# A change to a kernel

A Trainium2 kernel in Tile. Each change is traced through the code before it is run; then its result is given, and at the end why.

## The inputs

From the reference program:

~~~python
kernel_name = 'mk_xattn_ffn_d2_seqx_r8_ca89b7'
~~~

The reference program's inputs, by name, type and shape:

~~~text
x: float32 [64, 128, 128]
fside_BxSxS_0: float32 [64, 128, 128]
ctx_1024: float32 [64, 120, 128]
L0_xattn_Wq: float32 [128, 128]
L0_xattn_bq: float32 [128]
L0_xattn_Wk: float32 [128, 128]
L0_xattn_bk: float32 [128]
L0_xattn_Wv: float32 [128, 128]
L0_xattn_bv: float32 [128]
L0_xattn_Wp: float32 [128, 128]
L0_xattn_bp: float32 [128]
L0_ffn_wqkv: float32 [24, 128]
L0_ffn_w1: float32 [8, 704, 128]
L0_ffn_w2: float32 [8, 128, 352]
L1_xattn_W_q: float32 [128, 128]
L1_xattn_b_q: float32 [128]
L1_xattn_W_k: float32 [128, 128]
L1_xattn_b_k: float32 [128]
L1_xattn_W_v: float32 [128, 128]
L1_xattn_b_v: float32 [128]
L1_xattn_W_o: float32 [128, 128]
L1_xattn_b_o: float32 [128]
L1_ffn_Wg: float32 [8, 128]
L1_ffn_bg: float32 [8]
L1_ffn_W1: float32 [8, 64, 128]
L1_ffn_W2: float32 [8, 128, 64]
~~~

## The kernel

This version passes the check below. Parts that the changes do not touch are left out, as marked.

~~~python
from contextlib import ExitStack
import concourse.bass as bass
import concourse.tile as tile
from concourse import mybir
from concourse.masks import make_identity
from concourse._compat import with_exitstack
F32 = mybir.dt.float32
I32 = mybir.dt.int32
AF = mybir.ActivationFunctionType
ALU = mybir.AluOpType
AX = mybir.AxisListType
PSUM = bass.MemoryType.PSUM
ET = mybir.EngineType
ORDERED = {ET.PE, ET.Activation, ET.DVE, ET.Pool}
B = 64
GB = 4
NG = B // GB
S = 128
D = 128
H = 16
HD = 8
NV = 2
NS = 4
KF = 128
KC = 120
E = 8
ROW = D + E
F = 352
NF = 3
TT = 256
CAP = B * S + TT
NTL = (2 * B * S + E * (TT - 1)) // TT
GA = 10
NA = (2 * GA * GB * S - E * (TT - 1)) // TT
R = 64
EPS = 1e-5
SCALE = HD ** -0.5
BIG = 3.0e38
@with_exitstack
def transformer_kernel(ctx, tc, a, out):
    nc = tc.nc
    const = ctx.enter_context(tc.tile_pool(name="const", bufs=1))
    resid = ctx.enter_context(tc.tile_pool(name="resid", bufs=1))
    xg = []
    for g in range(NG):
        t = resid.tile([S, GB, D], F32, name=f"x_{g}", tag=f"x_{g}")
        xg.append(t)
    def load_x(g):
        nc.sync.dma_start(
            xg[g], a["x"][g * GB : (g + 1) * GB].rearrange("b p d -> p b d")
        )
    for g in range(4):
        load_x(g)
    ident = const.tile([128, 128], F32, name="ident")
    make_identity(nc, ident)
    power = const.tile([128, 1], F32, name="power")
    nc.vector.memset(power, -0.5)
    def load_const(name, shape, src):
        t = const.tile(shape, F32, name=f"c_{name}", tag=f"c_{name}")
        nc.sync.dma_start(t, src)
        return t
    def load_row(name, n):
        return load_const(name, [128, n], a[name].partition_broadcast(128))
    def attention_weights(p):
        return dict(
            wq=load_const(p + "wq", [D, NV, 128], a[p + "wq"]),
            wk=load_const(p + "wk", [D, NV, 128], a[p + "wk"]),
            wv=load_const(p + "wv", [D, D], a[p + "wv"]),
            wo=load_const(p + "wo", [D, D], a[p + "wo"]),
            bq=load_const(p + "bq", [128, NS], a[p + "bq"]),
            bk=load_const(p + "bk", [128, NV], a[p + "bk"]),
            bv=load_row(p + "bv", D),
            bo=load_row(p + "bo", D),
        )
    hmask = load_const("hmask", [128, 2], a["hmask"])
    l0 = attention_weights("a0_")
    stat = ctx.enter_context(tc.tile_pool(name="stat", bufs=4))
    rows = ctx.enter_context(tc.tile_pool(name="rows", bufs=2))
    class Norm:
        def __init__(self, n):
            self.mv = const.tile([S, B, 2], F32, name=f"mv_{n}", tag=f"mv_{n}")
            self.rstd = const.tile([S, B], F32, name=f"rstd_{n}", tag=f"rstd_{n}")
            self.n = n
            self.halves = {}
        def stats(self, b):
            if self.n < 2:
                if b % GB == 0:
                    self.halves[b // GB] = stat.tile(
                        [S, GB, 6], F32, name=f"st{self.n}", tag=f"st{self.n}", bufs=3
                    )
                nc.vector.bn_stats(self.halves[b // GB][:, b % GB, :], xg[b // GB][:, b % GB, :])
                return
            st = stat.tile([S, 6], F32, name="st", tag="st")
            nc.vector.bn_stats(st, xg[b // GB][:, b % GB, :])
            nc.vector.bn_aggr(self.mv[:, b, :], st)
        def put_together(self, g):
            st = self.halves[g]
            part = slice(g * GB, g * GB + GB)
            m, r = self.mv[:, part, 0], self.rstd[:, part]
            d = stat.tile([S, 2, GB], F32, name="d", tag="d")
# ... lines 101 to 110 left out
        def roots(self, b0, b1):
            if self.n < 2:
                for g in range(b0 // GB, b1 // GB):
                    self.put_together(g)
                return
            r = self.rstd[:, b0:b1]
            nc.gpsimd.tensor_scalar(r, self.mv[:, b0:b1, 1], EPS, 1.0, ALU.add, ALU.mult)
            nc.gpsimd.tensor_tensor(r, r, power.to_broadcast([S, b1 - b0]), ALU.pow)
            nc.gpsimd.tensor_scalar(
                self.mv[:, b0:b1, 0], self.mv[:, b0:b1, 0], -1.0, 1.0, ALU.mult, ALU.mult
            )
        def normed(self, g, pool=rows, bufs=1, width=D, xn=None, js=range(GB)):
            if xn is None:
                xn = pool.tile([S, GB, width], F32, name="xn", tag="xn", bufs=bufs)
            for j in js:
                b = g * GB + j
                nc.gpsimd.tensor_scalar(
                    xn[:, j, :D], xg[g][:, j, :], self.mv[:, b, 0:1], self.rstd[:, b : b + 1],
                    ALU.add, ALU.mult,
                )
            return xn
        def turned(self, made, pt, dst):
            for j in range(GB):
                nc.tensor.transpose(pt[:, j * S : (j + 1) * S], made[:, j, :D], ident)
            nc.scalar.copy(dst, pt)
    norms = [Norm(n) for n in range(4)]
    keep = ctx.enter_context(tc.tile_pool(name="keep", bufs=1))
    K2, VS, NM = [], [], []
    for s in range(2):
        k = keep.tile([128, NV, GB, KF + KC], F32, name=f"k2_{s}", tag=f"k2_{s}")
        K2.append(k)
        v = keep.tile([KF, GB, H // 2, 2, 32], F32, name=f"v_{s}", tag=f"v_{s}")
# ... lines 143 to 146 left out
        m = keep.tile([S, 2, 128], F32, name=f"nm_{s}", tag=f"nm_{s}")
        nc.gpsimd.memset(m, 0.0)
        NM.append(m)
    def keys_of(w, src, g, v, n0, pk):
        nc.tensor.matmul(
            pk[:, : GB * n0], lhsT=w["wk"][:, v, :],
            rhs=src.rearrange("d b k -> d (b k)"), start=True, stop=True,
        )
        nc.scalar.activation(
            K2[g % 2][:, v, :, 0:n0], pk[:, : GB * n0].rearrange("p (b k) -> p b k", b=GB),
            AF.Identity, bias=w["bk"][:, v : v + 1],
        )
# ... lines 159 to 172 left out
    def attention(layer, w, norm, first, aside):
        chunks = [(0, KF), (KF, KC)] if first else [(0, KC)]
        nc_ = len(chunks)
        nk = sum(n for _, n in chunks)
        n0 = chunks[0][1]
        with ExitStack() as es:
            work = es.enter_context(tc.tile_pool(name=f"work{layer}", bufs=2))
            banks = es.enter_context(tc.tile_pool(name=f"banks{layer}", bufs=8, space=PSUM))
            k2 = [t[:, :, :, :nk] for t in K2]
            vs = [[cv[0][:n0]] for cv in VS]
            if first:
                for s in range(2):
                    v = work.tile([128, GB, H // 2, 2, 32], F32, name="vc", tag="vc")
                    vs[s].append(v[:KC])
            nm = NM
            src, q4s, xnTs, ps_, pavs, pts, ots, normed = {}, {}, {}, {}, {}, {}, {}, {}
            def loads(g):
                n = KF if first else KC
                t = work.tile([D, GB, n], F32, name="kvT", tag="kvT")
                nc.sync.dma_start(t, a["fsideT" if first else "ctxT"][:, g * GB : (g + 1) * GB, :])
                src[g] = t
            def context(g):
                if first:
                    s = g % 2
                    for v in range(NV):
                        nc.sync.dma_start(
                            k2[s][:, v, :, KF:], a["ctx_k"][:, v, g * GB : (g + 1) * GB, :]
                        )
                    nc.sync.dma_start(
                        vs[s][1].rearrange("k b h i w -> k b (h i w)"),
                        a["ctx_v"][:, g * GB : (g + 1) * GB, :],
                    )
            def mtile():
                return banks.tile([128, 512], F32, name="bank", tag="bank")
            def prep_x(g):
                xnT = work.tile([D, GB * S], F32, name="xnT", tag="xnT", bufs=1)
                norm.turned(normed.pop(g), mtile(), xnT)
                xnTs[g] = xnT
                q4s[g] = work.tile([128, GB, NS, S], F32, name="q4", tag="q4", bufs=3)
            def prep_q(g, v):
                pq = mtile()
                nc.tensor.matmul(pq, lhsT=w["wq"][:, v, :], rhs=xnTs[g], start=True, stop=True)
                for i in range(2):
                    s = 2 * v + i
                    nc.scalar.activation(
                        q4s[g][:, :, s, :], pq.rearrange("p (b q) -> p b q", b=GB),
                        AF.Identity, bias=w["bq"][:, s : s + 1], scale=hmask[:, i : i + 1],
                    )
            def prep_k(g, v):
                keys_of(w, src[g], g, v, n0, mtile())
            def prep_v(g):
                values_of(w, src[g], g, n0, mtile())
            def prep_batch(j):
                if j == 0:
                    xnT = work.tile([D, GB * S], F32, name="xnT", tag="xnT", bufs=1)
                    xnTs[0] = xnT
                    q4s[0] = work.tile([128, GB, NS, S], F32, name="q4", tag="q4", bufs=3)
                made = aside.normed(j)
                cols = slice(j * S, (j + 1) * S)
                pt = mtile()
                nc.tensor.transpose(pt[:, :S], made[:, j, :D], ident)
                nc.scalar.copy(xnTs[0][:, cols], pt[:, :S])
                pq = mtile()
                for v in range(NV):
                    nc.tensor.matmul(
                        pq[:, v * S : (v + 1) * S], lhsT=w["wq"][:, v, :], rhs=xnTs[0][:, cols],
                        start=True, stop=True,
                    )
                for v in range(NV):
                    for i in range(2):
                        t = 2 * v + i
                        nc.scalar.activation(
                            q4s[0][:, j, t, :], pq[:, v * S : (v + 1) * S],
                            AF.Identity, bias=w["bq"][:, t : t + 1], scale=hmask[:, i : i + 1],
                        )
            def prep(it, half):
                g, j = it // GB + 1, it % GB
                if not first:
                    if g == 1:
                        if (j, half) == (2, 1):
                            prep_v(1)
                        elif j == 1:
                            prep_k(1, half)
                    elif g < NG:
                        pieces = (
                            (), (lambda: prep_k(g, 0), lambda: prep_k(g, 1)),
                            (lambda: prep_v(g), lambda: prep_x(g)),
                            (lambda: prep_q(g, 0), lambda: prep_q(g, 1)),
                        )[j]
                        if half < len(pieces):
                            pieces[half]()
                    return
                if it == half == 0:
                    norm_of(1)
                    prep_x(1)
                if (j, half) == (3, 1):
                    if g + 1 < NG:
                        prep_x(g + 1)
                elif g >= NG:
                    return
                elif half == 0 and j < 2:
                    prep_q(g, j)
                elif (j, half) == (1, 1):
                    prep_k(g, 0)
                elif (j, half) == (2, 1):
                    prep_v(g)
                elif (j, half) == (3, 0):
                    prep_k(g, 1)
            def max_bank(b, ra, v):
                g, j = divmod(b, GB)
                r = slice(32 * ra, 32 * ra + 32)
                slots = range(2 * v, 2 * v + 2) if first else range(NS)
                pa = mtile()[:, : len(slots) * nk].rearrange("q (s k) -> q s k", k=nk)
                def mm(u, s):
                    nc.tensor.matmul(
                        pa[:, u, :], lhsT=q4s[g][r, j, s, :], rhs=k2[g % 2][r, s // 2, j, :],
                        start=True, stop=True,
                    )
                half = len(slots) // 2
                parts = [
                    lambda p=p: [mm(u, s) for u, s in enumerate(slots) if u // half == p]
                    for p in range(2)
                ]
                def reduce():
                    nc.vector.tensor_reduce(
                        nm[b % 2][:, :, 32 * ra + 16 + v : 32 * ra + 18].rearrange("q i v -> q v i")[
                            :, : len(slots) // 2
                        ],
                        pa.rearrange("q (v i) k -> q v i k", i=2), AX.X, ALU.max, negate=True,
                    )
                return parts, reduce
            def score_bank(b, ra, c):
                g, j = divmod(b, GB)
                k0, n = chunks[c]
                r = slice(32 * ra, 32 * ra + 32)
                pb = mtile()
                def mm(v):
                    nc.tensor.matmul(
                        pb[:n, v * 256 : (v + 1) * 256],
                        lhsT=k2[g % 2][r, v, j, k0 : k0 + n],
                        rhs=q4s[g][r, j, 2 * v : 2 * v + 2, :].rearrange("p s q -> p (s q)"),
                        start=True, stop=True,
                    )
                def exp():
                    nc.scalar.activation(ps_[b][:n, c, ra, :], pb[:n], AF.Exp, scale=SCALE)
                return [lambda: mm(0), lambda: mm(1)], exp
            def round_(ba, bc, rnd):
                one, two = ((0, 2), (1, 3)) if rnd % 2 == 0 else ((1, 3), (0, 2))
                left = [max_bank(ba, ra, rnd // 2) for ra in one] if ba is not None else []
                right = [score_bank(bc, ra, rnd // 2) for ra in two] if bc is not None else []
                banks = [x for pair in zip(left, right) for x in pair] if left and right else left + right
                for u in range(2):
                    for parts, _ in banks:
                        parts[u]()
                for _, after_ in banks:
                    after_()
            def shift(b):
                g, j = divmod(b, GB)
                pm = mtile()[:, : 2 * S]
                for i in range(2):
                    nc.tensor.transpose(pm[:, i * S : (i + 1) * S], nm[b % 2][:, i, :], ident)
                q = q4s[g][:, j, :, :].rearrange("p (v i) q -> p v (i q)", i=2)
                nc.vector.tensor_tensor(
                    q, q, pm.unsqueeze(1).to_broadcast([128, NV, 2 * S]), ALU.add
                )
            def values(b, v):
                g, j = divmod(b, GB)
                if v == 0:
                    pavs[b] = mtile()
                pav = pavs[b]
                p = ps_[b]
                for i in range(2):
                    for c, (_, n) in enumerate(chunks):
                        for ra in range(4):
                            nc.tensor.matmul(
                                pav[32 * ra : 32 * ra + 32, v * S : (v + 1) * S],
                                lhsT=vs[g % 2][c][:, j, 4 * v + ra, i, :],
                                rhs=p[:n, c, ra, (2 * v + i) * S : (2 * v + i + 1) * S],
                                start=(i == 0 and c == 0), stop=(i == 1 and c == nc_ - 1),
                            )
            def out1(b):
                ov = rows.tile([128, NV * S], F32, name="ov", tag="ov")
                nc.scalar.copy(ov, pavs.pop(b)[:, : NV * S])
                ots[b] = ov
            def out2(b):
                ov = ots.pop(b)
                pt = mtile()
                for v in range(NV):
                    nc.tensor.transpose(pt[:, v * 128 : (v + 1) * 128], ov[:, v * S : (v + 1) * S], ident)
                pt = pt[:, : NV * 128].rearrange("q (h w) -> q h w", w=16)
                rs = stat.tile([S, H], F32, name="rs", tag="rs")
                nc.vector.reciprocal(rs, pt[:, :, HD])
                o = rows.tile([S, H, HD], F32, name="o", tag="o")
                nc.vector.tensor_tensor(
                    o, pt[:, :, 0:HD], rs.unsqueeze(2).to_broadcast([S, H, HD]), ALU.mult
                )
                pts[b] = o
            def out3(b):
                pt = mtile()
                nc.tensor.transpose(pt[:, :S], pts.pop(b).rearrange("q h d -> q (h d)"), ident)
                oT = rows.tile([D, S], F32, name="oT", tag="oT")
                nc.scalar.copy(oT, pt[:, :S])
                oTs[b] = oT
            def out4(b):
                po = mtile()
                nc.tensor.matmul(po[:, :D], lhsT=oTs.pop(b), rhs=w["wo"], start=True, stop=True)
                pos_[b] = po
            def out5(b):
                xr = xg[b // GB][:, b % GB, :]
                nc.vector.tensor_tensor(xr, xr, pos_.pop(b)[:, :D], ALU.add)
                aside.made(b)
            def norm_of(g):
                if g < NG:
                    normed[g] = norm.normed(g)
                    nc.gpsimd.tensor_tensor(
                        xg[g], xg[g], w["bo"].unsqueeze(1).to_broadcast([S, GB, D]), ALU.add
                    )
            if first:
                loads(0)
                context(0)
                yield
                norm_of(0)
                prep_k(0, 0)
                prep_k(0, 1)
                prep_v(0)
                prep_x(0)
                prep_q(0, 0)
                prep_q(0, 1)
            else:
                prep_batch(0)
            loads(1)
            oTs, pos_ = {}, {}
            for it in range(B + (4 if first else 5)):
                def on(back, *steps):
                    b = it - back
                    if 0 <= b < B:
                        for f in steps:
                            f(b)
                def rounds(*which):
                    ba = it if it < B else None
                    bc = it - 2 if 0 <= it - 2 < B else None
                    for r in which:
                        if ba is not None or bc is not None:
                            round_(ba, bc, r)
                if first and it % GB == 2:
                    norm_of(it // GB + 2)
                if 2 <= it <= B + 1:
                    ps_[it - 2] = work.tile([128, nc_, 4, 512], F32, name="p", tag="p")
                on(3, lambda b: values(b, 0), lambda b: values(b, 1), out1)
                if it % GB == 0 and 0 < it // GB + 1 < NG:
                    if it:
                        loads(it // GB + 1)
                if it % GB == 2 and it // GB + 1 < NG:
                    context(it // GB + 1)
                rounds(0, 1)
                if first:
                    on(3, out2)
                    on(4, out4, out5)
                    on(1, shift)
                    aside.ahead(it)
                    prep(it, 0)
                    aside.call(it, mtile)
                    rounds(2, 3)
                    on(3, out3)
                    prep(it, 1)
                    aside.call(it, mtile)
                    aside.end(it, work, mtile)
                else:
                    if it < GB - 1:
                        prep_batch(it + 1)
                    prep(it, 0)
                    on(4, out3)
                    on(3, out2)
                    on(5, out4)
                    prep(it, 1)
                    on(1, shift)
                    on(5, out5)
                    aside.ahead(it)
                    if it == GB - 1 or it > GB and it % GB == 1:
                        norm_of(it // GB + 1)
                    if it == 1:
                        nc.gpsimd.tensor_tensor(
                            xg[0], xg[0], w["bo"].unsqueeze(1).to_broadcast([S, GB, D]), ALU.add
                        )
                    if it == GB - 1:
                        prep_x(1)
                        prep_q(1, 0)
                        prep_q(1, 1)
                    aside.fetch_for(it)
                    aside.call(it, mtile)
                    aside.call(it, mtile)
                ps_.pop(it - 3, None)
                yield
            aside.rest(mtile)
    QM = 2 * GB
    order = const.tile([128, E], F32, name="order")
    for e in range(E):
        nc.vector.memset(order[:, e : e + 1], float(E - e))
    class Router:
        def __init__(self, pool, layer, norm, nlog, wr, logits, chosen, xnT_of, parts, when=(7, 8)):
            self.rp = pool
            self.norm, self.nlog, self.wr = norm, nlog, wr
            self.when, self.layer = when, layer
            self.logits, self.chosen, self.xnT_of, self.parts = logits, chosen, xnT_of, parts
            self.lg, self.rows, self.mtile, self.t = {}, {}, None, -1
            self.done, self.last, self.probe = 0, [], None
            self.gens = [self.back(), self.front(), self.sent()]
            self.due = [0, 0, 0]
        def call(self, probe, mtile):
            self.mtile, self.probe = mtile, probe
            self.t += 1
            for k, gen in enumerate(self.gens):
                if self.due[k] <= self.t:
                    self.due[k] = next(gen, 1 << 30)
        def rest(self, mtile):
            self.mtile = mtile
            self.t = 1 << 20
            while min(self.due) < 1 << 30:
                self.call(None, mtile)
        def sent(self):
            while self.last or min(self.due[:2]) < 1 << 30:
                if self.last:
                    self.last.pop(0)(self.probe)
                yield self.t + (2 if self.t < 2 * B else 1)
        def front(self):
            for q, gs in enumerate(self.parts):
                for u, g in enumerate(gs):
                    made_at, at = self.when
                    yield 2 * (GB * g + made_at)
                    self.norm.roots(GB * g, GB * g + GB)
                    made = self.norm.normed(g, self.rp, 6, ROW)
                    yield 2 * (GB * g + at)
                    xnT = self.xnT_of(g)
                    self.norm.turned(made, self.mtile(), xnT)
                    yield 2 * (GB * g + at) + 1
                    if u == 0:
                        self.lg[q] = self.rp.tile([S, QM, 3 * E], F32, name="lg", tag="lg", bufs=2)[
                            :, :, : self.nlog
                        ]
                        self.rows[q] = []
                    self.rows[q].append(made)
                    pl = self.mtile()[:, : GB * self.nlog]
                    for j in range(GB):
                        nc.tensor.matmul(
                            pl[:, j * self.nlog : (j + 1) * self.nlog],
                            lhsT=xnT[:, j * S : (j + 1) * S], rhs=self.wr, start=True, stop=True,
                        )
                    nc.vector.tensor_copy(
                        self.lg[q][:, u * GB : u * GB + GB, :],
                        pl.rearrange("p (b l) -> p b l", b=GB),
                    )
                self.done = q + 1
        def back(self):
            for q, gs in enumerate(self.parts):
                while self.done <= q:
                    yield 0
                n = len(gs) * GB
                lg = self.lg.pop(q)[:, :n, :]
                l = []
                yield from self.logits(self, lg, n, l)
                yield from self.best(l[0], n, l)
                yield from self.chosen(self, gs[0] * GB, n, self.rows.pop(q), *l[1:])
        def tl(self, name, n, w=E):
            return self.rp.tile([S, QM, w], F32, name=name, tag=name)[:, :n, :]
        def best(self, lg, n, l):
            tl = self.tl
            def wide(x):
                return x.to_broadcast([S, n, E])
            order_b = order.unsqueeze(1).to_broadcast([S, n, E])
            def first_at(l, m, name):
                eq = tl("eq", n)
                nc.vector.tensor_tensor(eq, l, wide(m), ALU.is_equal)
                nc.vector.tensor_tensor(eq, eq, order_b, ALU.mult)
                at = tl("at", n, 1)
                nc.vector.tensor_reduce(at, eq, AX.X, ALU.max)
                one = tl(name, n)
                nc.vector.tensor_tensor(one, order_b, wide(at), ALU.is_equal)
                return one
            m1, m2 = tl("m1", n, 1), tl("m2", n, 1)
            nc.vector.tensor_reduce(m1, lg, AX.X, ALU.max)
            yield 0
            one1 = first_at(lg, m1, "one1")
# ... lines 555 to 557 left out
            rest = tl("rest", n)
            nc.vector.tensor_tensor(rest, lg, cap, ALU.min)
            nc.vector.tensor_reduce(m2, rest, AX.X, ALU.max)
            yield 0
# ... lines 562 to 568 left out
        def shares(self, e2, n, of=1.0):
            s1, s2 = self.tl("s1", n, 1), self.tl("s2", n, 1)
            nc.vector.tensor_scalar(s1, e2, 1.0 / of, 1.0 / of, ALU.mult, ALU.add)
            nc.vector.reciprocal(s1, s1)
            nc.vector.tensor_tensor(s2, e2, s1, ALU.mult)
            return s1, s2
    def logits0(rt, mix, n, l):
# ... lines 576 to 579 left out
        p = rt.rp.tile([S, QM, E, E], F32, name="pp", tag="pp")[:, :n]
# ... lines 581 to 596 left out
    def logits1(rt, lg, n, l):
        nc.vector.tensor_tensor(lg, lg, bg.unsqueeze(1).to_broadcast([S, n, E]), ALU.add)
        l.append(lg)
        yield 0
    hbm = ctx.enter_context(tc.tile_pool(name="hbm", bufs=1, space=bass.MemoryType.DRAM))
    xs = hbm.tile([E * CAP, ROW], F32, name="xs", tag="xs")
    ys = hbm.tile([NTL * TT, D], F32, name="ys", tag="ys")
    place = ctx.enter_context(tc.tile_pool(name="place", bufs=1))
    at = place.tile([S, B, 2], I32, name="at", tag="at")
    posns = place.tile([S, 2, B], F32, name="posns", tag="posns")
    chosen = place.tile([S, 2, B, E], F32, name="chosen", tag="chosen")
    spacer = place.tile([1, 1], F32, name="spacer", tag="spacer")
    zero = place.tile([S, 2, ROW], F32, name="zero", tag="zero")
# ... lines 610 to 615 left out
    AFTER = mybir.DependencyInfo(mybir.DependencyClass.Sync, mybir.DependencyReason.DATA)
    DEEP = 4
    scatters = []
    def behind(ins, earlier):
        for e in earlier:
            tc.add_manual_dep(ins.ins, e.ins.name, AFTER, reason="rows of one array")
    def scatter(probe, j, k, xn):
        if probe is None:
            nc.gpsimd.memset(spacer, 0.0)
        else:
            nc.gpsimd.tensor_copy(spacer, probe)
        s = nc.gpsimd.indirect_dma_start(
            xs, bass.IndirectOffsetOnAxis(at[:, j, k : k + 1], 0), xn, None
        )
        if scatters:
            tc.declare_no_dep(s.ins, group="scatters", reason="rows of their own")
        behind(s, [scatters[-DEEP] if len(scatters) >= DEEP else spare])
        tc.add_to_no_dep_group("scatters", s.ins)
        scatters.append(s)
    def dispatch(rt, q0, n, made, one1, one2, e2):
# ... lines 636 to 638 left out
        for k, (one, share) in enumerate(zip((one1, one2), rt.shares(e2, n))):
            nc.gpsimd.tensor_copy(chosen[:, k, q0 : q0 + n, :], one)
            nc.gpsimd.tensor_tensor(two[k], one, share.to_broadcast([S, n, E]), ALU.mult)
        for u, xn in enumerate(made):
# ... lines 643 to 651 left out
        counts = rt.rp.tile([S, 2, E, QM], F32, name="counts", tag="counts")[:, :, :, :n]
        nc.vector.tensor_copy(counts, pm.rearrange("p u q e -> p u e q"))
        yield 0
        sums = rt.rp.tile([S, 1 + E * QM], F32, name="sums", tag="sums")[:, : 1 + E * n]
        nc.vector.memset(sums[:, 0:1], 0.0)
        flat = rt.rp.tile([S, E * QM], F32, name="flat", tag="flat")[:, : E * n]
# ... lines 658 to 663 left out
        start = rt.rp.tile([S, E], F32, name="start", tag="start")
        nc.vector.tensor_tensor(start, filled[-1] if filled else first_row, low[:, :, 0], ALU.subtract)
        after = place.tile([S, E], F32, name=f"filled_{q0}", tag=f"filled_{q0}")
        nc.vector.tensor_tensor(after, start, high[:, :, n - 1], ALU.add)
        filled.append(after)
        yield 0
        row = rt.rp.tile([S, E, QM], F32, name="row", tag="row")[:, :, :n]
# ... lines 671 to 678 left out
        for j in range(n):
            rt.last.append(lambda probe, j=j: [scatter(probe, q0 + j, k, made[j // GB][:, j % GB, :]) for k in range(2)])
    lists_ = ctx.enter_context(tc.tile_pool(name="lists", bufs=1))
    back = place.tile([S, B, 2], I32, name="back", tag="back")
    def small(name, shape, dt=F32):
        return lists_.tile(shape, dt, name=name, tag=name)
    TILES = {}
    def value(ap, most):
        return nc.values_load(
            ap, engines=(ET.SP,), min_val=0, max_val=most,
            skip_runtime_bounds_check_because="it is clamped where it is made",
        )
    def tiles_before(top, name, more):
# ... lines 692 to 694 left out
        if not more:
            nc.vector.tensor_scalar(count, count, float(TT - 1), None, ALU.subtract)
        used = small("used", shape)
        nc.vector.tensor_tensor(
# ... lines 699 to 703 left out
    def summed(nt, name):
        begin = small(f"begin_{name}", [S, 1 + E])
        nc.vector.memset(begin[:, 0:1], 0.0)
        nc.vector.tensor_tensor_scan(begin[:, 1:], nt, zero[:, 0, :E], 0.0, ALU.add, ALU.add)
        return begin
    def tile_list(name, n, begin, off):
# ... lines 710 to 719 left out
        yield
        nc.vector.tensor_scalar(te, te, 1.0, None, ALU.subtract)
        nc.vector.tensor_tensor(ge, ge, off[0:1, :].unsqueeze(1).to_broadcast(shape), ALU.mult)
        yield
        nc.vector.tensor_reduce(tr, ge, AX.X, ALU.max)
        nc.vector.tensor_tensor(none, t, begin[0:1, E:].to_broadcast([1, n]), ALU.is_ge)
        nc.vector.tensor_scalar(none, none, float(E * CAP), None, ALU.mult)
        yield
        nc.vector.scalar_tensor_tensor(tr, t, float(TT), tr, ALU.mult, ALU.add)
        nc.vector.tensor_tensor(tr, tr, none, ALU.add)
        nc.vector.tensor_scalar(tr, tr, float(E * CAP - TT), None, ALU.min)
        yield
        te_i, tr_i = small(f"te_i_{name}", [1, n], I32), small(f"tr_i_{name}", [1, n], I32)
# ... lines 733 to 735 left out
        yield
    def lists():
        while len(filled) < GA // 2:
            yield
        nt = tiles_before(filled[GA // 2 - 1], "a", False)
        yield
        begin_a = summed(nt, "a")
        off = small("off_a", [S, E])
        nc.vector.scalar_tensor_tensor(off, begin_a[:, :E], -float(TT), first_row, ALU.mult, ALU.add)
        yield
        yield from tile_list("a", NA, begin_a, off)
        while len(filled) < NG // 2:
            yield
        top = filled[-1]
        nt = tiles_before(top, "b", True)
        yield
        in_a, cut = small("in_a", [S, E]), small("cut", [S, 1 + E])
        nc.vector.tensor_scalar(cut, begin_a, float(NA), None, ALU.min)
        nc.vector.tensor_tensor(in_a, cut[:, 1:], cut[:, :E], ALU.subtract)
        nc.vector.tensor_tensor(nt, nt, in_a, ALU.subtract)
        begin_b = summed(nt, "b")
        yield
        off, two = small("off_b", [S, E]), small("two", [S, E])
        nc.vector.tensor_tensor(two, in_a, begin_b[:, :E], ALU.subtract)
        nc.vector.scalar_tensor_tensor(off, two, float(TT), first_row, ALU.mult, ALU.add)
        top_i = small("top_i", [1, E], I32)
        nc.vector.tensor_copy(top_i, top[0:1, :])
        TILES["top"] = top_i
        yield
        yield from tile_list("b", NTL - NA, begin_b, off)
        first, more, move = small("first", [S, E]), small("more", [S, E]), small("move", [S, E])
        nc.vector.scalar_tensor_tensor(first, in_a, float(TT), first_row, ALU.mult, ALU.add)
        nc.vector.scalar_tensor_tensor(move, begin_a[:, :E], float(TT), first_row, ALU.mult, ALU.subtract)
        nc.vector.tensor_tensor(more, two, begin_a[:, :E], ALU.add)
        nc.vector.tensor_scalar(more, more, float(NA), -float(TT), ALU.subtract, ALU.mult)
        for k in range(2):
            got = []
            for n, col in enumerate((first, move, more)):
                yield
                prod, by = small("prod", [S, B, E]), small(f"by_{n}", [S, B])
                nc.vector.tensor_tensor(
                    prod, chosen[:, k], col.unsqueeze(1).to_broadcast([S, B, E]), ALU.mult
                )
                yield
                nc.vector.tensor_reduce(by, prod, AX.X, ALU.add)
                got.append(by)
            yield
            at_, move_, more_ = got
            nc.vector.tensor_tensor(at_, posns[:, k], at_, ALU.is_ge)
            nc.vector.tensor_tensor(more_, more_, at_, ALU.mult)
            nc.vector.tensor_tensor(move_, move_, more_, ALU.add)
            nc.vector.tensor_tensor(back[:, :, k], move_, posns[:, k], ALU.add)
    SLOTS = 5
    def tile_stage(work, mtile):
        w_of, x_of, xT_of, hT_of, share_of, y_of = {}, {}, {}, {}, {}, {}
        probes = [None]
        zeros_left = list(range(E))
        def slot(t):
            if t % SLOTS < 3:
                s = work.tile([128, GB, NS, S], F32, name="q4", tag="q4", bufs=3)
                return s.rearrange("p b s q -> p (b s q)")
            s = work.tile([128, GB, H // 2, 2, 32], F32, name="vc", tag="vc")
            return s.rearrange("p b h i w -> p (b h i w)")
        def fetch(t):
            name, u = ("a", t) if t < NA else ("b", t - NA)
            te_i, tr_i = TILES[name]
            e = value(te_i[:, u : u + 1], E - 1)
# ... lines 803 to 821 left out
                    )
            w_of[t], x_of[t], share_of[t], y_of[t] = w, x, share, y
        def zeros(e):
            r = value(TILES["top"][:, e : e + 1], E * CAP - TT)
            z = nc.sync.dma_start(xs[bass.ds(r, TT)].rearrange("(h p) d -> p h d", p=S), zero)
            tc.declare_no_dep(z.ins, group="scatters", reason="rows of no token")
            tc.add_to_no_dep_group("scatters", z.ins)
        def turn(t):
            x = x_of.pop(t)
            pt = mtile()[:, :TT]
            for h in range(2):
                nc.tensor.transpose(pt[:, h * S : (h + 1) * S], x[:, h, :], ident)
            nc.scalar.copy(xT_of[t], pt)
        def hidden(t):
            w, xT = w_of[t], xT_of.pop(t)
            p = work.tile([128, 2, 4, 512], F32, name="p", tag="p").rearrange("p c a n -> p (c a n)")
            hT = p[:, : NF * TT].rearrange("p (c t) -> p c t", c=NF)
            for c in range(NF):
                ph = mtile().rearrange("p (u t) -> p u t", u=2)
                for u in range(2):
                    nc.tensor.matmul(
                        ph[:, u, :], lhsT=w[:, c, u * 128 : (u + 1) * 128], rhs=xT, start=True, stop=True
                    )
                sa = p[:, (NF + c) * TT : (NF + c + 1) * TT]
                nc.scalar.activation(sa, ph[:, 0, :], AF.Silu)
                nc.vector.tensor_tensor(hT[:, c, :], sa, ph[:, 1, :], ALU.mult)
            hT_of[t] = hT
        def project(t):
            w, hT = w_of.pop(t), hT_of.pop(t)
            po = mtile()[:, : 2 * D].rearrange("p (h d) -> p h d", h=2)
            for h in range(2):
                for c in range(NF):
                    nc.tensor.matmul(
                        po[:, h, :], lhsT=hT[:, c, h * S : (h + 1) * S], rhs=w[:, c, 256:],
                        start=(c == 0), stop=(c == NF - 1),
                    )
            y, share = y_of.pop(t), share_of.pop(t)
            for h in range(2):
                nc.vector.tensor_scalar(y[:, h, :], po[:, h, :], share[:, h, :], None, ALU.mult)
            nc.sync.dma_start(ys[t * TT : (t + 1) * TT].rearrange("(h p) d -> p h d", p=S), y)
            probes.append(y[0:1, 0, 0:1])
        def between(t):
            rt = aside0.router
            if min(rt.due) < 1 << 30:
                for _ in range(2):
                    rt.call(probes[-1], mtile)
            elif zeros_left and "top" in TILES:
                zeros(zeros_left.pop(0))
            next(aside0.steps, None)
            if t == NA:
                kvT = work.tile([D, GB, KF], F32, name="kvT", tag="kvT")
                kvT = kvT.rearrange("d b k -> d (b k)")[:, : GB * KC]
                kvT = kvT.rearrange("d (b k) -> d b k", b=GB)
                nc.sync.dma_start(kvT, a["ctxT"][:, 0:GB, :])
                probes[0] = kvT
            for v in range(NV):
                if t == NA + 6 + 2 * v:
                    keys_of(l1, probes[0], 0, v, KC, mtile())
            if t == NA + 10:
                values_of(l1, probes[0], 0, KC, mtile())
        for t in range(2):
            fetch(t)
            yield
        yield
        fetch(2)
        turn(0)
        for t in range(NTL):
            if t + 1 < NTL:
                turn(t + 1)
            hidden(t)
            if t:
                project(t - 1)
            if t + 3 < NTL:
                if t + 3 == NA:
                    assert len(filled) == NG // 2 and not zeros_left
                    for _ in aside0.steps:
                        pass
                fetch(t + 3)
            if t > 2:
                between(t)
            yield
        project(NTL - 1)
    LAG = 4
    class Ahead:
        def ahead(self, it):
            for b in range(*((4, 8), (8, 12), (12, 13), (13, 14))[it] if it < 4 else (it + 10, it + 11)):
                if b < B:
                    self.lead(b)
    class Aside0(Ahead):
        def __init__(self):
            parts = [(2 * k, 2 * k + 1) for k in range(NG // 2)]
            self.steps = lists()
            self.router = Router(rp, 0, norms[1], 3 * E, wr0, logits0, dispatch, self.xnT_of, parts)
        def xnT_of(self, g):
            return self.router.rp.tile([D, GB * S], F32, name="xnT", tag="xnT", bufs=1)
        def lead(self, b):
            norms[0].stats(b)
            if b % GB == GB - 1:
                norms[0].roots(b + 1 - GB, b + 1)
        def made(self, b):
            norms[1].stats(b)
        def call(self, it, mtile):
            b = min(it - LAG, B - 1)
            probe = None if b < 0 else norms[1].halves[b // GB][0:1, b % GB, 1:2]
            self.router.call(probe, mtile)
            next(self.steps, None)
        def end(self, it, work, mtile):
            if it == B - 2:
                self.tiles = tile_stage(work, mtile)
            if it >= B - 2:
                next(self.tiles)
        def rest(self, mtile):
            for _ in self.tiles:
                pass
    wr0 = load_const("wqkvT", [D, 3 * E], a["wqkvT"])
    upper = load_const("upper", [128, 128], a["upper"])
    ones = load_const("ones", [128, 128], a["ones"])
    first_row = load_row("first_row", E)
    rp = ctx.enter_context(tc.tile_pool(name="route", bufs=1))
    aside0 = Aside0()
    steps = attention(0, l0, norms[0], True, aside0)
    next(steps)
    for b in range(GB):
        aside0.lead(b)
    next(steps)
    for g in range(4, NG):
        load_x(g)
    l1 = attention_weights("a1_")
    wr1 = load_const("wgT", [D, E], a["wgT"])
    bg = load_row("bg", E)
    lw1 = load_const("lw1T", [D, E * R], a["lw1T"])
    steps256 = load_row("steps256", CAP // TT)
    tiles = load_const("tiles", [1, NTL], a["tiles"])
    select = load_const("select", [128, 4, 128], a["select"])
    lw2 = load_const("lw2T", [128, 4, D], a["lw2T"].rearrange("(c p) d -> p c d", p=128))
    with tc.manual_schedule(engines=ORDERED):
        for _ in range(B - 2):
            next(steps)
    with tc.manual_schedule(engines=ORDERED | {ET.SP}):
        for _ in steps:
            pass
    class Aside1:
        def __init__(self, pool):
            self.pool, self.got, self.b, self.xn = pool, {}, 0, None
            self.xnTs, self.gates, self.ready = {}, [], []
            for k in range(2):
                t = pool.tile([S, QM, 32], F32, name=f"gates_{k}", tag=f"gates_{k}")
                nc.gpsimd.memset(t, 0.0)
                self.gates.append(t)
            parts = [(2 * k, 2 * k + 1) for k in range(GA // 2)] + [(g,) for g in range(GA, NG)]
            self.router = Router(
                rp, 1, norms[3], E, wr1, logits1, self.weigh, self.xnT_of, parts, (8, 9)
            )
            self.work = self.experts()
        def fetch(self, n):
            for b in range(self.b, min(self.b + n, B)):
                if b % 2 == 0:
                    self.got[b // 2] = self.pool.tile([S, 2, 2, D], F32, name="yb", tag="yb", bufs=5)
                y = self.got[b // 2]
                for k in range(2):
                    nc.gpsimd.indirect_dma_start(
                        y[:, k, b % 2, :], None, ys,
                        bass.IndirectOffsetOnAxis(back[:, b, k : k + 1], 0),
                    )
            self.b = min(self.b + n, B)
        def lead(self, b):
            if b % 2 == 0:
                j, y = b % GB, self.got.pop(b // 2)
                x = xg[b // GB][:, j : j + 2, :]
                for k in range(2):
                    nc.gpsimd.tensor_tensor(x, x, y[:, k], ALU.add)
            norms[2].stats(b)
            if b < GB:
                if b % 2:
                    norms[2].roots(b - 1, b + 1)
                    self.xn = norms[2].normed(0, xn=self.xn, js=(b % GB - 1, b % GB))
            elif b % GB == GB - 1:
                norms[2].roots(b + 1 - GB, b + 1)
        def normed(self, j):
            return self.xn
        def made(self, b):
            norms[3].stats(b)
        def ahead(self, it):
            for b in ((2, 3), (), (4, 5), (6, 7), (8, 9), (10, 11))[it] if it < 6 else (it + 6,):
                if b < B:
                    self.lead(b)
        def fetch_for(self, it):
            self.fetch(2 if it < 5 else 1)
        def xnT_of(self, g):
            self.xnTs[g] = self.pool.tile([D, GB * S], F32, name="xnT", tag="xnT", bufs=4)
            return self.xnTs[g]
        def weigh(self, rt, q0, n, made, one1, one2, e2):
            t = self.gates[0]
            self.gates.reverse()
            for one, s in zip((one1, one2), rt.shares(e2, n, 2.0)):
                nc.vector.tensor_tensor(one, one, s.to_broadcast([S, n, E]), ALU.mult)
            nc.vector.tensor_tensor(t[:, :n, :E], one1, one2, ALU.add)
            for u in range(n // GB):
                self.ready.append((q0 // GB + u, t[:, u * GB : u * GB + GB, :]))
            yield 0
        def experts(self):
            for g in range(NG):
# ... lines 1024 to 1029 left out
                gT = self.pool.tile([128, S], F32, name="gT", tag="gT", bufs=1)
                nc.scalar.copy(gT, pt)
                xnT = self.xnTs.pop(g)
                hT = self.pool.tile([128, 4, GB * S], F32, name="h1", tag="h1", bufs=1)
# ... lines 1034 to 1051 left out
                for j0 in range(0, GB, 2):
# ... lines 1053 to 1065 left out
                    yield
        def call(self, it, mtile):
            self.mtile = mtile
            self.router.call(None, mtile)
            self.half = not getattr(self, "half", True)
            if self.half:
                next(self.work, None)
        def rest(self, mtile):
            self.mtile = mtile
            while next(self.work, self) is not self:
                for _ in range(3):
                    self.router.call(None, mtile)
    with ExitStack() as es:
        aside1 = Aside1(es.enter_context(tc.tile_pool(name="yb", bufs=1)))
# ... lines 1080 to 1083 left out
        with tc.manual_schedule(engines=ORDERED):
            for _ in attention(1, l1, norms[2], False, aside1):
                pass
def _laid_out(inp):
    import numpy as np
    A = {k: np.asarray(v) for k, v in inp.items()}
    def padded_w(w):
        p = np.zeros((w.shape[0], NV, 4, 32), np.float32)
        p[..., : 2 * HD] = w.reshape(-1, NV, 4, 2 * HD)
        return p.reshape(-1, NV, 128)
    def slots_b(b):
        p = np.zeros((4, 32, NV, 2), np.float32)
        for i in range(2):
            p[:, i * HD : (i + 1) * HD, :, i] = b.reshape(NV, 4, 2, HD)[:, :, i].transpose(1, 2, 0)
        return p.reshape(128, NS)
    def keys_b(b):
        p = padded_w(b.reshape(1, D)).reshape(NV, 4, 32).copy()
        for v in range(NV):
            p[v, :, 2 * HD + v] = 1.0
        return p.reshape(NV, 128).T
# ... lines 1104 to 1155 left out
def kernel(**inputs):
# ... lines 1157 to 1160 left out
    for name, v in _laid_out(inputs).items():
        arrays[f"in_{name}"] = v
        args[name] = nc.dram_tensor(
            f"in_{name}", v.shape, mybir.dt.from_np(v.dtype), kind="ExternalInput"
        ).ap()
    out = nc.dram_tensor("out_x", (B, S, D), F32, kind="ExternalOutput").ap()
# ... lines 1167 to 1171 left out
~~~

## The check

Each version is built for the chip and then run in the instruction-level simulator with its race detector on. The run must end, and the outputs must be finite and agree with the reference within bounds. A version can fail by a data race, a semaphore race, a deadlock, NaN or inf, wrong values, a read of memory that it has not written, or a refusal by the build. The simulator fills memory that was never written with NaN and refuses most reads of bytes that still belong to an earlier tile. Tile gives a tile its slot at its first write; tiles of one tag take their slots in the order in which the code first writes them, while other ready work may be reordered; a deadlock over slots is found when the kernel is built. The race detector takes semaphore waits and drains, with what follows from them, as order. Queue order serves between TensorE's matmuls and transposes, except in the row-tile case below; on another engine it does not order a compute instruction's write after an earlier compute instruction's read, whatever the distance. It also counts as data races, when nothing orders them, two engines on one PSUM bank and 32-partition quadrant, reads included; two matmuls from different row tiles of one tiling mode into one bank and quadrant; and two Pool instructions in which different Q7 cores both read or both write the same 16 partitions, the cores being counted from each operand's start partition. A wait on an engine's compute instruction covers its earlier compute instructions. Most reads of SBUF or PSUM bytes last written under another tensor's name are refused, padding included.

## Change 1, to the kernel above

~~~diff
--- before.py
+++ after.py
@@ -262,7 +262,7 @@
                         if half < len(pieces):
                             pieces[half]()
                     return
-                if it == half == 0:
+                if (it, half) == (0, 1):
                     norm_of(1)
                     prep_x(1)
                 if (j, half) == (3, 1):
@@ -270,8 +270,11 @@
                         prep_x(g + 1)
                 elif g >= NG:
                     return
-                elif half == 0 and j < 2:
+                elif half == 0 and j < 2 and it:
                     prep_q(g, j)
+                elif (it, half) == (1, 1):
+                    prep_q(g, 0)
+                    prep_k(g, 0)
                 elif (j, half) == (1, 1):
                     prep_k(g, 0)
                 elif (j, half) == (2, 1):
@@ -361,6 +364,7 @@
                     nc.tensor.transpose(pt[:, v * 128 : (v + 1) * 128], ov[:, v * S : (v + 1) * S], ident)
                 pt = pt[:, : NV * 128].rearrange("q (h w) -> q h w", w=16)
                 rs = stat.tile([S, H], F32, name="rs", tag="rs")
+                aside.probe = rs[0:1, 0:1]
                 nc.vector.reciprocal(rs, pt[:, :, HD])
                 o = rows.tile([S, H, HD], F32, name="o", tag="o")
                 nc.vector.tensor_tensor(
@@ -427,13 +431,13 @@
                 rounds(0, 1)
                 if first:
                     on(3, out2)
+                    prep(it, 0)
+                    rounds(2, 3)
+                    on(1, shift)
+                    on(3, out3)
+                    aside.call(it, mtile)
                     on(4, out4, out5)
-                    on(1, shift)
                     aside.ahead(it)
-                    prep(it, 0)
-                    aside.call(it, mtile)
-                    rounds(2, 3)
-                    on(3, out3)
                     prep(it, 1)
                     aside.call(it, mtile)
                     aside.end(it, work, mtile)
@@ -901,7 +905,6 @@
                 between(t)
             yield
         project(NTL - 1)
-    LAG = 4
     class Ahead:
         def ahead(self, it):
             for b in range(*((4, 8), (8, 12), (12, 13), (13, 14))[it] if it < 4 else (it + 10, it + 11)):
@@ -910,7 +913,7 @@
     class Aside0(Ahead):
         def __init__(self):
             parts = [(2 * k, 2 * k + 1) for k in range(NG // 2)]
-            self.steps = lists()
+            self.steps, self.probe = lists(), None
             self.router = Router(rp, 0, norms[1], 3 * E, wr0, logits0, dispatch, self.xnT_of, parts)
         def xnT_of(self, g):
             return self.router.rp.tile([D, GB * S], F32, name="xnT", tag="xnT", bufs=1)
@@ -921,9 +924,7 @@
         def made(self, b):
             norms[1].stats(b)
         def call(self, it, mtile):
-            b = min(it - LAG, B - 1)
-            probe = None if b < 0 else norms[1].halves[b // GB][0:1, b % GB, 1:2]
-            self.router.call(probe, mtile)
+            self.router.call(self.probe, mtile)
             next(self.steps, None)
         def end(self, it, work, mtile):
             if it == B - 2:
~~~

### Trace

1. The diff in order.
   - `prep`: `norm_of(1)` and `prep_x(1)` move from half 0 to half 1 of it 0 (tags `xn`, `xnT`, one slot each).
   - `prep`: `prep_q(1, 0)` moves from it 0 to (1, 1), just ahead of `prep_k(1, 0)` (tags `bank`, `q4`).
   - `out2`: `aside.probe = rs[0:1, 0:1]` is added (pool `stat`, tag `rs`, 4 slots).
   - The `first` branch of the loop: the old order is out2, out4, out5, shift, ahead, prep 0, call, rounds 2 and 3, out3, prep 1, call. The new order is out2, prep 0, rounds 2 and 3, shift, out3, call, out4, out5, ahead, prep 1, call.
   - `LAG` is removed. `Aside0` gets `self.probe = None`, and its `call` hands that on in place of a view of `norms[1].halves`.

2. First hunk: does `norm_of(1)` find its statistics? `norm.normed(1)` reads `mv` and `rstd` of batches 4 to 7. Those come from `ahead(0)`, whose range is (4, 8). In the new order `ahead(0)` follows prep half 0 and precedes half 1, so the move to (0, 1) puts `norm_of(1)` after it. The next user of the one `xn` slot is `norm_of(2)` at the top of it 2, after `prep_x(1)` has consumed the tile. Its statistics, 8 to 11, come from `ahead(1)`. At it 6 `norm_of(3)` needs 12 to 15, which `ahead` at its 2, 3, 4 and 5 gives. This place holds.

3. Second hunk, by hand.
   - (0, 0): `it` is 0, so the `prep_q` arm is skipped and nothing runs.
   - (0, 1): `norm_of(1)`, `prep_x(1)`.
   - (1, 0): `prep_q(1, 1)`.
   - (1, 1): `prep_q(1, 0)`, `prep_k(1, 0)`.
   - (2, 1): `prep_v(1)`.
   - (3, 0): `prep_k(1, 1)`.
   - (3, 1): `prep_x(2)`.

   All of `q4s[1]` is written before `max_bank(4)` at it 4. `xnTs[1]` is read at its 1, before `prep_x(2)` reuses the one `xnT` slot. From it 4 on the old arms apply.

4. The shift after rounds 2 and 3. `shift(it-1)` reads `nm[(it-1) % 2]`, while the rounds at `it` write `nm[it % 2]`. The scores of batch it-1 run at it+1, after its shift. The scores at `it` are of batch it-2, shifted one trip earlier. Nothing breaks.

5. `out3(it-3)` now precedes `out4(it-4)`. Two `oT` tiles are live: the one for it-4, made last trip, and the new one. `rows` has `bufs=2`, and the next `oT` is first written one trip later, after `out4(it-4)` has been traced. `oTs` is keyed by batch, so `pop` takes the right tile. Each `bank` tile in these steps is read off in its own step or in the step right after, so no slot cycle shows among the 8.

6. The new probe. Who writes `rs` before a read? `nc.vector.reciprocal(rs, ...)` follows the assignment at once, and `aside.call` comes later in the trip. Before it 3 the probe is None, for which `scatter` has the memset branch. At it 67 the probe is still the `rs` of batch 63, whose slot nobody has retaken under layer 0. `nc.gpsimd.tensor_copy(spacer, probe)` is [1, 1] from SBUF, legal for Pool, which per the Trainium skill's GPSIMD page may not touch PSUM. In layer 1 the attribute is set on `Aside1` and unused by its `call`.

7. The moved first `aside.call` against `out5`. What does the router expect to be finished when called? `Router.call` does `self.t += 1` from -1, and the loop calls it twice a trip, so t is 2·it at the first call and 2·it + 1 at the second. `front` yields `2 * (GB * g + made_at)` with the default `when=(7, 8)`; `Aside0` passes no other. For g = 0 the first call at t = 0 sets the due time to 14.

8. At it = 7 the first call has t = 14, so `front` resumes there: `self.norm.roots(0, 4)`, which for `norms[1]` (n < 2) calls `put_together(0)`. That takes `st = self.halves[0]`, a [128, 4, 6] tile, and works on `part = slice(0, 4)`. Which of the four rows are written? `norms[1].stats(b)` is called by `aside.made(b)` at the end of `out5(b)`, and `out5` runs at it = b + 4. Batches 0, 1, 2 are written at its 4, 5, 6. Batch 3 is written at it 7 by `on(4, out4, out5)`.

9. In the old order `on(4, out4, out5)` stood ahead of both calls, so batch 3 was in place at t = 14, with no slack. In the new order the first call is traced before `on(4, out4, out5)`. Tile derives dependencies from trace order, so `put_together(0)` reads `st[:, 3, :]` with no earlier writer, and `bn_stats` of batch 3 becomes a write after that read. No wait can repair it.

10. Could those bytes hold something harmless? The `st1` tag has `bufs=3`, and groups 0, 1 and 2 take its slots for the first time. `stat` is an outer pool, with no pool closed before it in the printed lines. Row 3 of `halves[0]` was never written. The body of `put_together` is left out in part (lines 101 to 110), but `m, r` span all four batches and `d` is [S, 2, GB], so it fills statistics for all four from `st`.

11. In the same resumption `self.norm.normed(0, self.rp, 6, ROW)` reads `xg[0][:, 3, :]` before the attention output of batch 3 has been added, so those rows are wrong besides. A middle group repeats it: g = 8 is due at t = 78, the first call of it 39, while batch 35 gets its `out5` later in that trip. The last, g = 15, is due at t = 134, the first call of it 67, again ahead of `out5(63)`. From group 3 on the `st1` slot is a reused one, so row 3 there holds the earlier group's bytes under another tile's name.

12. Weighing: the reordered prep, shift, `oT` and probe all hold. The router's front reads the fourth batch's statistics one step too early for every group, on every schedule, first at it 7 for group 0. The first thing met should be the read of the unwritten row `st[:, 3, :]`. NaN in `rstd` and in the routed rows would be its consequence if the read itself were let through, and a reused slot's stale bytes follow at group 3. The forecast is a failure by a read of memory never written.

Verdict before the run: it reads memory that it has not written, or goes out of bounds (chance of passing: 3 in 100).

### Result

The version read memory that it had not written, or went out of bounds.

~~~text
RuntimeError: Attempt to read data for sbuf tensor st1_745 (id: 105) accessed memory that's partially uninitialized
~~~

## Trying a fix

Steps 8 and 9 found it. `st1_745` is a tile of tag `st1`, likely `halves[0]`: `put_together(0)` reads it at it 7, t = 14, before `out5(3)` fills row 3. Id 105 adds nothing. The first call must follow `out5`; one swap cures every group and the `xg` read.

~~~diff
--- before.py
+++ after.py
@@ -436,6 +436,6 @@
                     on(1, shift)
                     on(3, out3)
+                    on(4, out4, out5)
                     aside.call(it, mtile)
-                    on(4, out4, out5)
                     aside.ahead(it)
                     prep(it, 1)
~~~

At it 7 `out5(3)` now writes the fourth row and its residual before t = 14; g = 15 likewise gets batch 63 at it 67 before t = 134. Router times, and so its tile and scatter counts, stay as in the passing kernel. The `oT` tiles remain two against two slots, and no bank is added. What is left is a fault hidden behind the first in the new probe or the moved `prep`; the trace of both shows none. Chance of passing: 88 in 100.

The patched version passed the check.

The pass confirms that the swap cures the fault: `out5` is now traced ahead of the first call, for every group. The patched version was not run on a chip. It gives up one part of the new order, the first call's place ahead of `out4` and `out5`; the rest of the change stays, and no run tested its hunks singly. A later `when`, passed by `Aside0` as `Aside1` passes `(8, 9)`, is another place.

## Why change 1 failed

The rule is in the check: most reads of bytes that were never written are refused, and the one in `put_together` was. Tile orders accesses as they are traced, so a read traced before its write gets no wait for it. Before the change only the order of the lines protected the read, as nothing in `front` tests that the batch is done.

A chip would be harmed (not run): row 3 would hold leftover bytes and `normed` would read `xg` without that batch's attention output, so the routed rows would be wrong.

The trace in hindsight. The forecast of a failure was right, and so was its kind. Steps 7 to 9 decided it, and they hold. Step 10 rested on the left-out lines of `put_together`; the message, naming a tile of tag `st1`, supports its reading. The second fault, step 11's early read of `xg[0][:, 3, :]`, is absent from the patched version, where `front` calls `normed` at t = 14, now after `out5(3)`. The pass also shows that the moved prep, shift, `oT` and probe, taken together, satisfy the check.

To carry over. When a change reorders steps within a software-pipelined trip, recompute on which call each timed generator resumes, and check that the last write it consumes is traced before that very call, not merely in the same trip.
